# A change to a kernel

A Trainium2 kernel in Tile for eight cores. Each change is traced through the code before it is run; then its result is given, and at the end why.

## The inputs

From the reference program:

~~~python
kernel_name = 'mk_prb_d1_jaxref_r4_2107a5'
_drawn_inputs = setup_float32
def setup_float32(seed: int=0):
    np.random.seed(seed)
    _w = jnp.asarray
    def _L0_attn_setup():
        import jax, jax.numpy as jnp
        import numpy as np
        DIM = 256
        HEADS = 16
        HEAD_DIM = DIM // HEADS
        DECAY = 0.95
        EPS = 1e-05
        def _decay_mask(S, dtype):
            idx = jnp.arange(S)
            diff = (idx[:, None] - idx[None, :]).astype(jnp.float32)
            mask = jnp.where(diff >= 0, jnp.exp(diff * np.log(DECAY)), 0.0)
            return mask.astype(dtype)
        key = jax.random.key(0)
        ks = jax.random.split(key, 11)
        B, S, D = (2, 512, DIM)
        s = 1.0 / np.sqrt(D)
        inp = {'x': jax.random.normal(ks[0], (B, S, D), dtype=jnp.float32), 'Wq': jax.random.normal(ks[1], (D, D), dtype=jnp.float32) * s, 'bq': jnp.zeros((D,), jnp.float32), 'Wk': jax.random.normal(ks[2], (D, D), dtype=jnp.float32) * s, 'bk': jnp.zeros((D,), jnp.float32), 'Wv': jax.random.normal(ks[3], (D, D), dtype=jnp.float32) * s, 'bv': jnp.zeros((D,), jnp.float32), 'Wo': jax.random.normal(ks[4], (D, D), dtype=jnp.float32) * s, 'bo': jnp.zeros((D,), jnp.float32), 'gamma': jnp.ones((D,), jnp.float32), 'beta': jnp.zeros((D,), jnp.float32)}
        return inp
    _L0_attn_in = _L0_attn_setup()
    def _L0_ffn_setup():
        import jax, jax.numpy as jnp
        import numpy as np
        NUM_EXPERTS = 8
        EXPERT_CAPACITY = 2.0
        key = jax.random.key(0)
        k1, k2, k3, k4 = jax.random.split(key, 4)
        B, T, C, H, E = (4, 1024, 256, 1024, NUM_EXPERTS)
        x = jax.random.normal(k1, (B, T, C), jnp.float32)
        gate_w = jax.random.normal(k2, (C, E), jnp.float32) * 0.02
        w1 = jax.random.normal(k3, (E, C, H), jnp.float32) * 0.02
        w2 = jax.random.normal(k4, (E, H, C), jnp.float32) * 0.02
        return {'x': x, 'gate_w': gate_w, 'w1': w1, 'w2': w2}
    _L0_ffn_in = _L0_ffn_setup()
    _d = {'L0_attn_x': _L0_attn_in['x'], 'L0_attn_Wq': _L0_attn_in['Wq'], 'L0_attn_bq': _L0_attn_in['bq'], 'L0_attn_Wk': _L0_attn_in['Wk'], 'L0_attn_bk': _L0_attn_in['bk'], 'L0_attn_Wv': _L0_attn_in['Wv'], 'L0_attn_bv': _L0_attn_in['bv'], 'L0_attn_Wo': _L0_attn_in['Wo'], 'L0_attn_bo': _L0_attn_in['bo'], 'L0_attn_gamma': _L0_attn_in['gamma'], 'L0_attn_beta': _L0_attn_in['beta'], 'L0_ffn_gate_w': _L0_ffn_in['gate_w'], 'L0_ffn_w1': _L0_ffn_in['w1'], 'L0_ffn_w2': _L0_ffn_in['w2']}
    _x0 = _d['L0_attn_x']
    _d['L0_attn_x'] = jax.random.normal(jax.random.fold_in(jax.random.key(0), 1), (32, 512, 256), dtype=_x0.dtype)
    del _x0
    return _d
def setup_float32(seed=0):
    import zlib
    import numpy as np
    out = dict(_drawn_inputs(seed))
    spreads = {'L0_attn_bq': (0.0, 0.1),
     'L0_attn_bk': (0.0, 0.1),
     'L0_attn_bv': (0.0, 0.1),
     'L0_attn_bo': (0.0, 0.8),
     'L0_attn_gamma': (1.0, 0.2),
     'L0_attn_beta': (0.0, 0.1)}
    factors = {'L0_ffn_gate_w': 3.37, 'L0_ffn_w1': 2.975, 'L0_ffn_w2': 2.904}
    for name, (base, spread) in spreads.items():
        noise = np.random.default_rng([zlib.crc32(name.encode()), seed]).standard_normal(out[name].shape)
        drawn = base * np.exp(spread * noise) if base else spread * noise
        out[name] = jnp.asarray(drawn.astype(out[name].dtype))
    for name, factor in factors.items():
        out[name] = (out[name] * factor).astype(out[name].dtype)
    return out
def setup_inputs():
    return {k: jnp.asarray(v).astype(jnp.bfloat16) for k, v in setup_float32(0).items()}
~~~

## The kernel

This version passes the check below.

~~~python
import numpy as np
import concourse.bass as bass
from concourse import mybir
from concourse.libnrt import (
    PhysicalAddress,
    get_dma_mask_from_physical,
    logical_to_physical_core_id,
)
FP32 = mybir.dt.float32
BF16 = mybir.dt.bfloat16
FP16 = mybir.dt.float16
U16 = mybir.dt.uint16
U32 = mybir.dt.uint32
I32 = mybir.dt.int32
ALU = mybir.AluOpType
ACTF = mybir.ActivationFunctionType
AX = mybir.AxisListType
B = 4
S = 512
D = 256
E = 8
HID = 1024
DECAY = 0.95
EPS = 1e-5
def input_shard_spec():
    return {"L0_attn_x": (("core_a", "core_b", "hbm"), None, None)}
def _constants():
    k = np.arange(128)
    cols = {}
    cols["ident"] = np.eye(128)
    j, i = k[:, None], k[None, :]
    cols["tri"] = np.where(i >= j, DECAY ** (-(j + 1.0)), 0.0)
    blk = (j // 16 == i // 16).astype(np.float64)
    cols["bd"] = blk
    cols["grp"] = blk / 16.0
    cols["l16"] = (j % 16 == i % 16).astype(np.float64)
    cols["gq"] = np.broadcast_to(DECAY ** (i + 1.0), (128, 128))
    cols["rm"] = 2.0 * (j // 16 == np.arange(8)[None, :])
    cols["even"] = ((k // 16) % 2 == 0).astype(np.float64)[:, None]
    cols["odd"] = ((k // 16) % 2 == 1).astype(np.float64)[:, None]
    cols["gk"] = (DECAY ** (127.0 - k))[:, None]
    cols["gj"] = (DECAY ** (-(k + 1.0)))[:, None]
    cols["seg"] = np.where(k % 64 >= 32, 256.0, 0.0)[:, None]
    cols["mhalf"] = np.full((128, 16), -0.5)
    offs, parts, n = {}, [], 0
    for name, a in cols.items():
        offs[name] = (n, n + a.shape[1])
        n += a.shape[1]
        parts.append(a)
    return np.ascontiguousarray(np.concatenate(parts, axis=1).astype(np.float32)), offs
def kernel(tc, ins, outs):
    nc = tc.nc
    out = outs[0]
    x = ins["L0_attn_x"]
    mm = nc.tensor.matmul
    V, A, G, T = nc.vector, nc.scalar, nc.gpsimd, nc.tensor
    table, offs = _constants()
    const_dram = nc.inline_tensor(table, name="kconst")
    from contextlib import ExitStack
    with ExitStack() as es:
        one = es.enter_context(tc.sbuf_pool(name="one", bufs=1))
        wk = es.enter_context(tc.sbuf_pool(name="wk", bufs=2))
        ps = es.enter_context(tc.psum_pool(name="ps", bufs=1))
        dr = es.enter_context(tc.tile_pool(name="dr", bufs=1, space=bass.MemoryType.DRAM))
        recv = dr.tile([B, 7, S, D], BF16, name="recv")
        SCAT = [8, 8, 4, 4]
        NACC = [2, 2, 1, 1]
        accs = [[dr.tile([S, D], FP32, name=f"acc{b}{n}") for n in range(NACC[b])] for b in range(B)]
        cc = es.enter_context(tc.collective(replica_groups=[list(range(8))], shared_outs=[recv[:]], sems=7))
        xs = []
        for b in range(B):
            t = one.tile([128, 4, D], BF16, name=f"x{b}")
            nc.sync.dma_start(out=t[:], in_=x[b].rearrange("(c p) d -> p c d", p=128))
            xs.append(t)
        gate = one.tile([128, 2, E], BF16, name="gate")
        nc.sync.dma_start(out=gate[:], in_=ins["L0_ffn_gate_w"].rearrange("(k p) e -> p k e", p=128))
        cst = one.tile([128, table.shape[1]], FP32, name="cst")
        nc.sync.dma_start(out=cst[:], in_=const_dram[:])
        def C(name):
            lo, hi = offs[name]
            return cst[:, lo:hi]
        wq = one.tile([128, 2, D], BF16, name="wq")
        wkv = one.tile([128, 2, 2, D], BF16, name="wkv")
        wo = one.tile([128, 2, D], BF16, name="wo")
        nc.sync.dma_start(out=wq[:], in_=ins["L0_attn_Wq"].rearrange("(k p) d -> p k d", p=128))
        nc.sync.dma_start(out=wkv[:, :, 0, :], in_=ins["L0_attn_Wk"].rearrange("(k p) d -> p k d", p=128))
        nc.sync.dma_start(out=wkv[:, :, 1, :], in_=ins["L0_attn_Wv"].rearrange("(k p) d -> p k d", p=128))
        nc.sync.dma_start(out=wo[:], in_=ins["L0_attn_Wo"].rearrange("(k p) d -> p k d", p=128))
        vec_b = one.tile([128, 5, 2], BF16, name="vec_b")
        for n, key in enumerate(("bq", "bk", "bo", "gamma", "beta")):
            nc.sync.dma_start(out=vec_b[:, n, :], in_=ins["L0_attn_" + key].rearrange("(h p) -> p h", p=128))
        vec = one.tile([128, 5, 2], FP32, name="vec")
        bkv = one.tile([128, 2, D], BF16, name="bkv")
        nc.sync.dma_start(out=bkv[:, 0, :], in_=ins["L0_attn_bk"][:].partition_broadcast(128))
        nc.sync.dma_start(out=bkv[:, 1, :], in_=ins["L0_attn_bv"][:].partition_broadcast(128))
        w1 = one.tile([128, E, 2, HID], BF16, name="w1")
        w2 = one.tile([128, E, 8, D], BF16, name="w2")
        for e in range(E):
            nc.sync.dma_start(out=w1[:, e], in_=ins["L0_ffn_w1"][e].rearrange("(k p) h -> p k h", p=128))
            nc.sync.dma_start(out=w2[:, e], in_=ins["L0_ffn_w2"][e].rearrange("(k p) d -> p k d", p=128))
        zero = wk.tile([128, 4, D], FP32, name="base", bufs=3)
        G.memset(zero[:], 0.0)
        for b in range(B):
            if NACC[b] < 2:
                continue
            nc.sync.dma_start(out=accs[b][1].rearrange("(c p) d -> p c d", p=128), in_=zero[:])
        idb = one.tile([128, 128], BF16, name="idb")
        G.memset(idb[:], 1.0)
        G.affine_select(idb[:], idb[:], [[1, 128]], ALU.is_equal, 0.0, base=0, channel_multiplier=-1)
        warm = one.tile([128, 1], FP32, name="warm")
        V.memset(warm[:], 1.0)
        A.activation(warm[:], warm[:], ACTF.Sqrt)
        eps = one.tile([128, 1], FP32, name="eps")
        V.memset(eps[:], EPS)
        l16 = one.tile([128, 128], FP16, name="l16")
        G.tensor_copy(l16[:], C("l16"))
        tok = one.tile([128, 512], FP16, name="tok")
        G.iota(tok[:], [[1, 512]], base=0, channel_multiplier=0, allow_small_or_imprecise_dtypes=True)
        onesb = one.tile([128, 128], BF16, name="onesb")
        V.memset(onesb[:], 1.0)
        bkm = one.tile([128, 2, 2], FP32, name="bkm")
        bkg = one.tile([128, D], FP32, name="bkg")
        vp_bufs = []
        for n in range(8):
            t = one.tile([128, 8, 3, 16], BF16, name=f"vp{n}")
            G.memset(t[:], 0.0)
            vp_bufs.append(t)
        def mmtile(shape, dt=FP32, tag="mm", bufs=4, name="mmt"):
            return ps.tile(shape, dt, tag=tag, name=name, bufs=bufs)
        st = one.tile([128, 2, 2, B, 6], FP32, name="st")
        mv = one.tile([128, 2, 2, B, 2], FP32, name="mv")
        mvf = mv[:].rearrange("p h s b t -> p (h s b) t")
        sd = one.tile([128, 2, 2, B], FP32, name="sd")
        rstd4 = one.tile([128, 2, 2, B], FP32, name="rstd")
        rstd = rstd4[:].rearrange("p h s b -> p (h s b)")
        nt = one.tile([128, 2, 2, B], FP32, name="nt")
        gp = ps.tile([128, 16, E], FP32, name="gp", tag="o", bufs=2)
        xnT = [None] * B
        xTs = [None] * B
        def raw_transpose(b):
            tp = mmtile([128, 2, S], BF16)
            for k in range(2):
                for c in range(4):
                    T.transpose(tp[:, k, c * 128:(c + 1) * 128], xs[b][:, c, k * 128:(k + 1) * 128], idb[:])
            xT = wk.tile([128, 2, S], BF16, name="ynT")
            A.copy(xT[:], tp[:])
            xTs[b] = xT
        def gates(b):
            for c in range(4):
                sl = (c % 2) * 8 + (c // 2) * 4 + b
                for k in range(2):
                    mm(gp[:, sl, :], xTs[b][:, k, c * 128:(c + 1) * 128], gate[:, k, :], start=k == 0, stop=k == 1)
        def stats(b):
            for c in range(4):
                V.bn_stats(st[:, c % 2, c // 2, b, :], xs[b][:, c, :])
            for c in range(4):
                V.bn_aggr(mv[:, c % 2, c // 2, b, :], st[:, c % 2, c // 2, b, :])
        def rstds(bs):
            r0, n0, v0 = rstd4[:, :, :, bs], nt[:, :, :, bs], mv[:, :, :, bs, 1]
            A.activation(sd[:, :, :, bs], v0, ACTF.Sqrt, bias=eps[:])
            yield
            V.reciprocal(r0, sd[:, :, :, bs])
            V.tensor_tensor(n0, r0, r0, ALU.mult)
            V.scalar_tensor_tensor(n0, v0, EPS, n0, ALU.add, ALU.mult)
            V.tensor_scalar(n0, n0, -0.5, 1.5, ALU.mult, ALU.add)
            V.tensor_tensor(r0, r0, n0, ALU.mult)
            yield
        xns = [None] * B
        def center(b):
            xns[b] = one.tile([128, 4, D], BF16, name=f"xn{b}")
            for c in range(4):
                sl = (c % 2) * 8 + (c // 2) * 4 + b
                V.tensor_scalar(xns[b][:, c, :], xs[b][:, c, :], mvf[:, sl, 0:1], rstd[:, sl:sl + 1],
                                ALU.subtract, ALU.mult)
                yield
        def normalize(b):
            tp2 = mmtile([128, 2, S], BF16, name="tp")
            for k in range(2):
                for c in range(4):
                    T.transpose(tp2[:, k, c * 128:(c + 1) * 128], xns[b][:, c, k * 128:(k + 1) * 128], idb[:])
            t = one.tile([128, S, 2], BF16, name=f"xnT{b}")
            A.copy(t[:].rearrange("p s k -> p k s"), tp2[:])
            xnT[b] = t
        def run(g):
            for _ in g:
                pass
        gsum = one.tile([128, E], FP32, name="gsum")
        ET = mybir.EngineType
        with tc.manual_schedule(engines={ET.PE, ET.DVE, ET.Activation}):
            raw_transpose(0)
            stats(0)
            g0 = rstds(slice(0, 1))
            next(g0)
            raw_transpose(1)
            gates(0)
            stats(1)
            next(g0)
            raw_transpose(2)
            gates(1)
            run(center(0))
            normalize(0)
            stats(2)
            raw_transpose(3)
            gates(2)
            stats(3)
            g1 = rstds(slice(1, 4))
            next(g1)
            gs_ps = mmtile([128, E], tag="o", bufs=2)
            gates(3)
            for k in range(2):
                mm(gs_ps[:], onesb[:], gate[:, k, :], start=k == 0, stop=k == 1)
            A.activation(warm[:], warm[:], ACTF.Exp)
            V.tensor_copy(vec[:], vec_b[:])
            V.tensor_scalar(bkm[:, 0, :], vec[:, 1, :], C("even"), None, ALU.mult)
            V.tensor_scalar(bkm[:, 1, :], vec[:, 1, :], C("odd"), None, ALU.mult)
            V.tensor_scalar(bkg[:], bkv[:, 0, :], C("gk"), None, ALU.mult)
            V.tensor_copy(gsum[:], gs_ps[:])
            next(g1)
        def bc(ap, n):
            return ap.unsqueeze(2).to_broadcast([128, 16, n])
        t1 = one.tile([128, 16, E], FP32, name="t1")
        t2 = one.tile([128, 16, E], FP32, name="t2")
        p = one.tile([128, 16, E], FP32, name="p")
        sm = one.tile([128, 16], FP32, name="sm")
        mean = one.tile([128, 16], FP32, name="mean")
        V.tensor_copy(mean[:], mvf[:, :, 0])
        V.tensor_tensor(t1[:], bc(mean[:], E), gsum[:].unsqueeze(1).to_broadcast([128, 16, E]), ALU.mult)
        V.tensor_tensor(t2[:], gp[:], t1[:], ALU.subtract)
        V.tensor_tensor(t1[:], t2[:], bc(rstd, E), ALU.mult)
        V.tensor_reduce(sm[:], t1[:], axis=AX.X, op=ALU.max)
        V.tensor_tensor(t2[:], t1[:], bc(sm[:], E), ALU.subtract)
        A.activation(t1[:], t2[:], ACTF.Exp)
        A.activation(warm[:], t1[:, 0, 0:1], ACTF.Gelu)
        sm2 = one.tile([128, 16], FP32, name="sm2")
        V.tensor_reduce(sm2[:], t1[:], axis=AX.X, op=ALU.add)
        rc = one.tile([128, 16], FP32, name="rc")
        V.reciprocal(rc[:], sm2[:])
        V.tensor_tensor(p[:], t1[:], bc(rc[:], E), ALU.mult)
        gq4 = C("gq").unsqueeze(1).to_broadcast([128, 4, 128])
        tri4 = C("tri").unsqueeze(1).to_broadcast([128, 4, 128])
        bd2 = C("bd").unsqueeze(1).to_broadcast([128, 2, 128])
        count = [0]
        heads = [None] * B
        def after(inst, earlier, sync):
            kind = mybir.DependencyClass.Sync if sync else mybir.DependencyClass.NoSync
            tc.add_manual_dep(inst.ins, earlier.ins.name,
                              mybir.DependencyInfo(kind, mybir.DependencyReason.DATA), reason="group of array tiles")
        def together(group, ready):
            for inst in ready:
                after(group[0], inst, True)
            for a, b in zip(group, group[1:]):
                after(b, a, False)
        def project(b, light):
            xt = xnT[b]
            q = wk.tile([128, 2, S], BF16, name="q")
            ke = wk.tile([128, 2, S], BF16, name="ke")
            ko = wk.tile([128, 2, S], BF16, name="ko")
            for h in range(2):
                t = mmtile([128, S], name="qk")
                for k in range(2):
                    mm(t[:], wq[:, k, h * 128:(h + 1) * 128], xt[:, :, k], start=k == 0, stop=k == 1)
                V.scalar_tensor_tensor(
                    q[:, h, :].rearrange("p (c i) -> p c i", c=4),
                    t[:].rearrange("p (c i) -> p c i", c=4),
                    vec[:, 0, h:h + 1], gq4, ALU.add, ALU.mult)
                yield
                t = mmtile([128, S], name="qk")
                for k in range(2):
                    mm(t[:], wkv[:, k, 0, h * 128:(h + 1) * 128], xt[:, :, k], start=k == 0, stop=k == 1)
                A.activation(ke[:, h, :], t[:], ACTF.Identity, bias=bkm[:, 0, h:h + 1], scale=C("even"))
                A.activation(ko[:, h, :], t[:], ACTF.Identity, bias=bkm[:, 1, h:h + 1], scale=C("odd"))
            vps, states = [], [None]
            def rows(c):
                cs = slice(c * 128, (c + 1) * 128)
                t = mmtile([128, 2, D], name="kvn")
                lo = 0 if c < 3 else 1
                for k in range(2):
                    mm(t[:, lo:, :], xt[:, cs, k], wkv[:, k, lo:, :], start=k == 0, stop=k == 1 and not light)
                if light:
                    mm(t[:, lo:, :], onesb[0:1, :], bkv[0:1, lo:, :], start=False, stop=True)
                vp = vp_bufs[count[0] % 8]
                count[0] += 1
                vps.append(vp)
                kn = wk.tile([128, D], BF16, name="kn", bufs=3) if c < 3 else None
                if light:
                    A.copy(vp[:, :, 0::2, :], t[:, 1, :].rearrange("p (g t e) -> p g t e", t=2, e=16))
                    if c < 3:
                        A.activation(kn[:], t[:, 0, :], ACTF.Copy, scale=C("gk"))
                else:
                    V.tensor_tensor(
                        vp[:, :, 0::2, :],
                        t[:, 1, :].rearrange("p (g t e) -> p g t e", t=2, e=16),
                        bkv[:, 1, :].rearrange("p (g t e) -> p g t e", t=2, e=16),
                        ALU.add)
                    yield
                    if c < 3:
                        V.scalar_tensor_tensor(kn[:], t[:, 0, :], C("gk"), bkg[:], ALU.mult, ALU.add)
                        yield
                return kn
            def state(c, kn):
                kv = mmtile([128, 2, 128], name="kv")
                for h in range(2):
                    mm(kv[:, h, :], kn[:, h * 128:(h + 1) * 128],
                       vps[c][:, h * 4:h * 4 + 4, 0::2, :], start=True, stop=True)
                new = wk.tile([128, 2, 128], BF16, name="sbd", bufs=6)
                if c == 0:
                    V.tensor_tensor(new[:], kv[:], bd2, ALU.mult)
                    yield
                else:
                    tmp = wk.tile([128, 2, 128], FP32, name="kvm")
                    V.tensor_tensor(tmp[:], kv[:], bd2, ALU.mult)
                    yield
                    V.scalar_tensor_tensor(new[:], states[c][:], float(DECAY ** 128), tmp[:], ALU.mult, ALU.add)
                    yield
                states.append(new)
            nxt = yield from rows(0)
            for c in range(3):
                cur, nxt = nxt, (yield from rows(c + 1))
                yield from state(c, cur)
            heads[b] = (q, ke, ko, vps, states)
        outs_T = [None] * B
        def attend(b, light, between={}):
            q, ke, ko, vps, states = heads[b]
            aT = wk.tile([128, 2, S], BF16, name="aT")
            outs_T[b] = aT
            tag, nb = ("e", 2) if light else ("mm", 4)
            scored = []
            def scores(c):
                cs = slice(c * 128, (c + 1) * 128)
                sT = wk.tile([128, 4, 4, 128], BF16, name="sT", bufs=3)
                sc = [mmtile([128, 4, 128], name="sc") for _ in range(4)]
                group = []
                for n in range(4):
                    h, par = n // 2, n % 2
                    kk = ko if par else ke
                    for r in range(4):
                        rs = slice(32 * r, 32 * r + 32)
                        group.append(mm(sc[r][:, n, :], kk[rs, h, cs], q[rs, h, cs], start=True, stop=True))
                together(group, scored)
                scored.clear()
                masked = []
                for r in range(4):
                    if not light:
                        scored.append(V.tensor_tensor(sT[:, r], sc[r][:], tri4, ALU.mult))
                        masked.append(scored[-1])
                    else:
                        scored.append(A.activation(sT[:, r], sc[r][:], ACTF.Copy, scale=C("gj")))
                        masked.append(G.affine_select(sT[:, r], sT[:, r], [[0, 4], [1, 128]], ALU.is_ge, 0.0,
                                                      base=0, channel_multiplier=-1))
                return sT, masked
            def values(c, sT, masked):
                cs = slice(c * 128, (c + 1) * 128)
                at = mmtile([128, 2, 128], FP32, tag, nb, "at")
                group = []
                for h in range(2):
                    if c > 0:
                        for r in range(4):
                            rs = slice(32 * r, 32 * r + 32)
                            group.append(mm(at[rs, h, :], states[c][:, h, rs], q[:, h, cs], start=True, stop=False))
                    for par in range(2):
                        for r in range(4):
                            rs = slice(32 * r, 32 * r + 32)
                            w = vps[c][:, h * 4 + r, par:par + 2, :].rearrange("p t e -> p (t e)")
                            group.append(mm(at[rs, h, :], w, sT[:, r, h * 2 + par, :],
                                            start=(c == 0 and par == 0), stop=par == 1))
                together(group, masked)
                A.copy(aT[:, :, cs], at[:])
            nxt = scores(0)
            for c in range(4):
                cur, nxt = nxt, scores(c + 1) if c < 3 else None
                values(c, *cur)
                for f in between.get(c, ()):
                    f()
        def finish(b):
            aT = outs_T[b]
            mv2 = wk.tile([128, 2, 2], FP32, name="mv2")
            yts = []
            for h in range(2):
                t = mmtile([128, S], name="yt")
                for k in range(2):
                    mm(t[:], wo[:, k, h * 128:(h + 1) * 128], aT[:, k, :], start=k == 0, stop=k == 1)
                s6 = wk.tile([128, 6], FP32, name="s6")
                V.bn_stats(s6[:], t[:])
                V.bn_aggr(mv2[:, h, :], s6[:])
                ysb = wk.tile([128, S], FP32, name="ysb", bufs=2)
                A.copy(ysb[:], t[:])
                yts.append(ysb)
            me = wk.tile([128, 2, 2], FP32, name="me")
            sq = wk.tile([128, 2], FP32, name="sq")
            V.tensor_tensor(me[:, 0, :], mv2[:, :, 0], vec[:, 2, :], ALU.add)
            V.tensor_tensor(sq[:], me[:, 0, :], me[:, 0, :], ALU.mult)
            V.tensor_tensor(me[:, 1, :], mv2[:, :, 1], sq[:], ALU.add)
            gps = mmtile([128, 4])
            mm(gps[:], C("grp"), me[:].rearrange("p a b -> p (a b)"), start=True, stop=True)
            gm = wk.tile([128, 2, 2], FP32, name="gm")
            V.tensor_copy(gm[:], gps[:].rearrange("p (a b) -> p a b", a=2))
            gv = wk.tile([128, 2], FP32, name="gv")
            V.tensor_tensor(gv[:], gm[:, 0, :], gm[:, 0, :], ALU.mult)
            V.scalar_tensor_tensor(gv[:], gm[:, 1, :], EPS, gv[:], ALU.add, ALU.subtract)
            gr = wk.tile([128, 2], FP32, name="gr")
            gi = wk.tile([128, 2], I32, name="gi")
            V.tensor_scalar(gi[:], gv[:].bitcast(I32), 1, None, ALU.logical_shift_right)
            V.tensor_scalar(gr[:].bitcast(I32), gi[:], -1.0, float(0x5F3759DF), ALU.mult, ALU.add)
            for _ in range(3):
                gt = wk.tile([128, 2], FP32, name="gt")
                V.tensor_tensor(gt[:], gr[:], gr[:], ALU.mult)
                V.scalar_tensor_tensor(gt[:], gt[:], -0.5, gv[:], ALU.mult, ALU.mult)
                V.scalar_tensor_tensor(gr[:], gt[:], 1.5, gr[:], ALU.add, ALU.mult)
            ga = wk.tile([128, 2], FP32, name="ga")
            gb = wk.tile([128, 2], FP32, name="gb")
            V.tensor_tensor(ga[:], gr[:], vec[:, 3, :], ALU.mult)
            V.tensor_tensor(gb[:], vec[:, 2, :], gm[:, 0, :], ALU.subtract)
            V.tensor_tensor(gb[:], gb[:], ga[:], ALU.mult)
            V.tensor_tensor(gb[:], gb[:], vec[:, 4, :], ALU.add)
            yn = wk.tile([128, 2, S], BF16, name="ynT")
            for h in range(2):
                V.tensor_scalar(yn[:, h, :], yts[h][:], ga[:, h:h + 1], gb[:, h:h + 1], ALU.mult, ALU.add)
            base = wk.tile([128, 4, D], FP32, name="base", bufs=3)
            for j in range(2):
                ob = ps.tile([128, 2, D], FP32, name="ob", tag="o", bufs=2)
                for n in range(4):
                    c, h = 2 * j + n // 2, n % 2
                    mm(ob[:, n // 2, h * 128:(h + 1) * 128], yn[:, h, c * 128:(c + 1) * 128], idb[:],
                       start=n == 0, stop=n == 3, skip_group_check=True)
                V.tensor_tensor(base[:, 2 * j:2 * j + 2, :], ob[:], xs[b][:, 2 * j:2 * j + 2, :], ALU.add)
            nc.sync.dma_start(out=accs[b][0].rearrange("(c p) d -> p c d", p=128), in_=base[:])
        att = [project(0, True), center(1), center(2), center(3)]
        def step():
            while att:
                try:
                    next(att[0])
                    return
                except StopIteration:
                    att.pop(0)
        pt_ps = mmtile([64, 2, 128], tag="o", bufs=2)
        pf = p[:].rearrange("p (h s) e -> p h (s e)", h=2)
        for hf in range(2):
            T.transpose(pt_ps[:, hf, :], pf[:, hf, :], C("ident"))
        work = [one.tile([64, 256], FP32, name=f"work{n}") for n in range(3)]
        vals = one.tile([64, 16, 8], FP32, name="vals")
        idxu = one.tile([64, 16, 8], U32, name="idxu")
        idxf = one.tile([64, 16, 8], FP32, name="idxf")
        with tc.manual_schedule(engines={ET.DVE}):
            cur = pt_ps[:].rearrange("p h t -> p (h t)")
            for r in range(16):
                V.max(vals[:, r, :], cur)
                step()
                if r < 15:
                    nxt = work[r % 3][:]
                    V.match_replace(nxt, vals[:, r, :], cur, -1.0)
                V.max_index(idxu[:, r, :], vals[:, r, :], cur)
                cur = nxt
            V.tensor_scalar(idxf[:], idxu[:], C("seg")[0:64], None, ALU.add)
        vf = vals[:].rearrange("p r e -> p (r e)")
        xf = idxf[:].rearrange("p r e -> p (r e)")
        vir = one.tile([64, 2, 128], FP32, name="vir")
        V.tensor_copy(vir[:, 0, :], vf[:, ::-1])
        V.tensor_copy(vir[:, 1, :], xf[:, ::-1])
        mg = mmtile([128, 4, 64], tag="o", bufs=2)
        for n, t in enumerate((vf, xf, vir[:, 0, :], vir[:, 1, :])):
            T.transpose(mg[:, n, :], t, C("ident")[0:64, 0:64])
        ms = one.tile([128, 4, 64], FP32, name="ms")
        V.tensor_copy(ms[:], mg[:])
        va, ia, vb, ib = ms[:, 0, 0:32], ms[:, 1, 0:32], ms[:, 2, 32:64], ms[:, 3, 32:64]
        pv = one.tile([128, 32], FP32, name="pv")
        ix = one.tile([128, 32], FP32, name="ix")
        sel = one.tile([128, 32], FP32, name="sel")
        dif = one.tile([128, 32], FP32, name="dif")
        V.tensor_tensor(sel[:], va, vb, ALU.is_ge)
        V.tensor_tensor(dif[:], ia, ib, ALU.subtract)
        V.tensor_tensor(dif[:], dif[:], sel[:], ALU.mult)
        V.tensor_tensor(ix[:], dif[:], ib, ALU.add)
        V.tensor_tensor(pv[:], va, vb, ALU.max)
        ixu = one.tile([128, 32], U32, name="ixu")
        rr = one.tile([128, 32, 8], FP16, name="rr")
        iw_ps = mmtile([128, 32, 8], tag="o", bufs=2)
        iw = one.tile([128, 32, 8], U16, name="iw")
        for lo, hi in ((0, 8), (8, 32)):
            n = hi - lo
            V.tensor_tensor(
                rr[:, lo:hi, :],
                ix[:, lo:hi].unsqueeze(2).to_broadcast([128, n, 8]),
                C("rm").unsqueeze(1).to_broadcast([128, n, 8]),
                ALU.mult,
            )
            mm(iw_ps[:, lo:hi, :].rearrange("p a b -> p (a b)"), l16[:],
               rr[:, lo:hi, :].rearrange("p a b -> p (a b)"), start=True, stop=True)
            V.tensor_copy(iw[:, lo:hi, :], iw_ps[:, lo:hi, :])
        V.tensor_copy(ixu[:], ix[:])
        outb = [None] * B
        pieces = {0: [(0, 0, 4)], 1: [(1, 0, 4)], 2: [(2, 0, 4)], 3: [(3 + c, c, c + 1) for c in range(4)]}
        out_r = out.rearrange("(c b) t d -> c b t d", b=B)
        def send(b):
            for arm in tc.SwitchCoreId([mybir.EngineType.Pool, mybir.EngineType.SP], n=256):
                rank = arm.logical % 8
                base = arm.logical - rank
                phys = [logical_to_physical_core_id(base + r, arm.node_id_4, trn_type="TRN2") for r in range(8)]
                if rank == 0:
                    if b == 0:
                        cc.wait_entry_barrier(synchronizes=[recv[:]])
                    inc = sum(bin(get_dma_mask_from_physical(phys[r], phys[0])).count("1") for r in range(1, 8))
                    todo = pieces[b] + [None]
                    for i, own in enumerate(todo):
                        if own:
                            _, c0, c1 = own
                            nc.sync.dma_start(
                                out=out_r[0, b, c0 * 128:c1 * 128, :].rearrange("(c p) d -> p c d", p=128),
                                in_=outb[b][:, c0:c1, :])
                        if i:
                            n, c0, c1 = todo[i - 1]
                            src = recv[b, :, c0 * 128:c1 * 128, :]
                            cc.wait_inc(cc.sems[n], inc, acquire=[src])
                            nc.sync.dma_start(out=out_r[1:8, b, c0 * 128:c1 * 128, :], in_=src)
                else:
                    pa = PhysicalAddress.from_phys(phys[0], node_id=arm.node_id_4)
                    mask = get_dma_mask_from_physical(phys[rank], phys[0])
                    for n, c0, c1 in pieces[b]:
                        cc.remote_dma(
                            recv[b, rank - 1, c0 * 128:c1 * 128, :].rearrange("(c p) d -> p c d", p=128),
                            outb[b][:, c0:c1, :],
                            remote_sem=cc.sems[n],
                            pid=pa.pnc, routing_id=pa.rid, dma_engine_mask=mask)
        gathered = []
        def gather(n):
            for _ in range(n):
                be = len(gathered)
                if be == B * E:
                    return
                xin = wk.tile([128, 128, 2], BF16, name="xin", bufs=16)
                G.indirect_copy(xin[:], xnT[be // E][:], iw[:, be, :], i_know_this_is_slow=True)
                gathered.append(xin)
        def experts(b):
            last = b == B - 1
            xins = gathered[b * E:b * E + E]
            hTs, ys = {}, {}
            scat = SCAT[b]
            def up(e):
                hT = wk.tile([128, 8, 128], BF16, name="hT", bufs=3)
                for half in range(2):
                    hp = ps.tile([128, 4, 128], FP32, name="hp", tag="e", bufs=2)
                    for c in range(4):
                        hc = half * 4 + c
                        for k in range(2):
                            mm(hp[:, c, :], w1[:, e, k, hc * 128:(hc + 1) * 128], xins[e][:, :, k], start=k == 0, stop=k == 1)
                    A.activation(hT[:, half * 4:half * 4 + 4, :], hp[:], ACTF.Gelu)
                hTs[e] = hT
            def down(e):
                yp = ps.tile([128, D], FP32, name="yp", tag="e", bufs=2)
                for hc in range(8):
                    mm(yp[:], hTs[e][:, hc, :], w2[:, e, hc, :], start=hc == 0, stop=hc == 7)
                be = b * E + e
                y = wk.tile([128, D], BF16, name="y", bufs=12)
                if e < scat:
                    A.activation(y[:], yp[:], ACTF.Copy, scale=pv[:, be:be + 1])
                    G.indirect_dma_start(
                        out=accs[b][e % NACC[b]][:, :], out_offset=bass.IndirectOffsetOnAxis(ap=ixu[:, be:be + 1], axis=0),
                        in_=y[:], in_offset=None, compute_op=ALU.add)
                else:
                    A.copy(y[:], yp[:])
                ys[e] = y
            pts = {}
            obs = []
            def spread(e):
                be = b * E + e
                pt = wk.tile([128, S], BF16, name="pt", bufs=4)
                V.tensor_scalar(pt[:], tok[:], ix[:, be:be + 1], pv[:, be:be + 1], ALU.is_equal, ALU.mult)
                pts[e] = pt
            def combine(e):
                if not obs:
                    obs.extend(ps.tile([128, 2, D], FP32, name="ob", tag="o", bufs=2) for _ in range(2))
                spread(e)
                for c in range(4):
                    mm(obs[c // 2][:, c % 2, :], pts[e][:, c * 128:(c + 1) * 128], ys[e][:],
                       start=e == scat and c % 2 == 0, stop=e == E - 1 and c % 2 == 1, skip_group_check=True)
            def read_back():
                t = [wk.tile([128, 4, D], FP32, name="base", bufs=3) for _ in range(NACC[b])]
                for n in range(NACC[b]):
                    nc.sync.dma_start(out=t[n][:], in_=accs[b][n].rearrange("(c p) d -> p c d", p=128))
                return t
            o = one.tile([128, 4, D], BF16, name=f"outb{b}")
            outb[b] = o
            back = None
            for e in range(E + 2):
                if e < E:
                    up(e)
                if 1 <= e < E + 1:
                    down(e - 1)
                    if not last:
                        gather(1)
                    if e == scat:
                        back = read_back()
                        if len(back) > 1 and scat < E:
                            V.tensor_tensor(back[0][:], back[0][:], back[1][:], ALU.add)
                    if b and e == 4:
                        send(b - 1)
                if not last and scat <= e - 2:
                    combine(e - 2)
            if last:
                for e in range(scat, E):
                    spread(e)
                for c in range(4):
                    t = ps.tile([128, D], FP32, name="obc", tag="o", bufs=2)
                    for e in range(scat, E):
                        mm(t[:], pts[e][:, c * 128:(c + 1) * 128], ys[e][:], start=e == scat, stop=e == E - 1)
                    V.tensor_tensor(o[:, c, :], t[:], back[0][:, c, :], ALU.add)
                send(b)
            elif scat < E:
                for j in range(2):
                    V.tensor_tensor(o[:, 2 * j:2 * j + 2, :], obs[j][:], back[0][:, 2 * j:2 * j + 2, :], ALU.add)
            elif len(back) > 1:
                V.tensor_tensor(o[:], back[0][:], back[1][:], ALU.add)
            else:
                V.tensor_copy(o[:], back[0][:])
        for g in att:
            run(g)
        with tc.manual_schedule(engines={ET.Pool}):
            attend(0, True, {2: [lambda: normalize(1)]})
            gather(8)
            run(project(1, False))
            gather(4)
            finish(0)
            attend(1, False)
            normalize(2)
            finish(1)
            experts(0)
            run(project(2, False))
            attend(2, False)
            normalize(3)
            finish(2)
            experts(1)
            run(project(3, False))
            attend(3, False)
            finish(3)
            experts(2)
            experts(3)
~~~

## The check

Each version is built for the chip and then run in the instruction-level simulator with its race detector on. The run must end, and the outputs must be finite and agree with the reference within bounds. A version can fail by a data race, a semaphore race, a deadlock, NaN or inf, wrong values, a read of memory that it has not written, or a refusal by the build. The simulator fills memory that was never written with NaN and refuses most reads of bytes that still belong to an earlier tile. Tile gives a tile its slot at its first write; tiles of one tag take their slots in the order in which the code first writes them, while other ready work may be reordered; a deadlock over slots is found when the kernel is built.

## Change 1, to the kernel above

~~~diff
--- before.py
+++ after.py
@@ -63,7 +63,7 @@
         ps = es.enter_context(tc.psum_pool(name="ps", bufs=1))
         dr = es.enter_context(tc.tile_pool(name="dr", bufs=1, space=bass.MemoryType.DRAM))
         recv = dr.tile([B, 7, S, D], BF16, name="recv")
-        SCAT = [8, 8, 4, 4]
+        SCAT = [8, 8, 4, 0]
         NACC = [2, 2, 1, 1]
         accs = [[dr.tile([S, D], FP32, name=f"acc{b}{n}") for n in range(NACC[b])] for b in range(B)]
         cc = es.enter_context(tc.collective(replica_groups=[list(range(8))], shared_outs=[recv[:]], sems=7))
@@ -319,6 +319,7 @@
                 yield from state(c, cur)
             heads[b] = (q, ke, ko, vps, states)
         outs_T = [None] * B
+        bases = [None] * B
         def attend(b, light, between={}):
             q, ke, ko, vps, states = heads[b]
             aT = wk.tile([128, 2, S], BF16, name="aT")
@@ -423,7 +424,9 @@
                     mm(ob[:, n // 2, h * 128:(h + 1) * 128], yn[:, h, c * 128:(c + 1) * 128], idb[:],
                        start=n == 0, stop=n == 3, skip_group_check=True)
                 V.tensor_tensor(base[:, 2 * j:2 * j + 2, :], ob[:], xs[b][:, 2 * j:2 * j + 2, :], ALU.add)
-            nc.sync.dma_start(out=accs[b][0].rearrange("(c p) d -> p c d", p=128), in_=base[:])
+            if SCAT[b]:
+                nc.sync.dma_start(out=accs[b][0].rearrange("(c p) d -> p c d", p=128), in_=base[:])
+            bases[b] = base
         att = [project(0, True), center(1), center(2), center(3)]
         def step():
             while att:
@@ -521,6 +524,7 @@
                             remote_sem=cc.sems[n],
                             pid=pa.pnc, routing_id=pa.rid, dma_engine_mask=mask)
         gathered = []
+        RB = 7
         def gather(n):
             for _ in range(n):
                 be = len(gathered)
@@ -575,11 +579,11 @@
             def read_back():
                 t = [wk.tile([128, 4, D], FP32, name="base", bufs=3) for _ in range(NACC[b])]
                 for n in range(NACC[b]):
-                    nc.sync.dma_start(out=t[n][:], in_=accs[b][n].rearrange("(c p) d -> p c d", p=128))
+                    (nc.scalar if last else nc.sync).dma_start(out=t[n][:], in_=accs[b][n].rearrange("(c p) d -> p c d", p=128))
                 return t
             o = one.tile([128, 4, D], BF16, name=f"outb{b}")
             outb[b] = o
-            back = None
+            back = [] if scat else [bases[b]]
             for e in range(E + 2):
                 if e < E:
                     up(e)
@@ -587,11 +591,11 @@
                     down(e - 1)
                     if not last:
                         gather(1)
-                    if e == scat:
+                    if not back and (e == RB if last else e == scat):
                         back = read_back()
                         if len(back) > 1 and scat < E:
                             V.tensor_tensor(back[0][:], back[0][:], back[1][:], ALU.add)
-                    if b and e == 4:
+                    if b and e == 1:
                         send(b - 1)
                 if not last and scat <= e - 2:
                     combine(e - 2)
~~~

### Trace

1. The diff, hunk by hunk.
 - `SCAT` for batch 3 goes from 4 to 0. This reaches `scat` in `experts(3)`: the scatter branch, the `spread` loop, the `obc` accumulation and tags `y`, `pt`, `o`.
 - `bases` is a new Python list of four entries.
 - `finish` stores `base` to `accs[b][0]` only if `SCAT[b]`, and keeps the tile in `bases[b]` (tag `base`, 3 bufs).
 - `RB = 7` is a new constant.
 - `read_back` issues from `nc.scalar` for the last batch.
 - `back` starts as `[]`, or as `[bases[b]]` when `scat` is 0.
 - The read-back condition changes, and `send(b - 1)` moves from e == 4 to e == 1.

2. Does `back` exist before each use? For b = 0 and 1, `scat` is 8 and `back` is `[]`. At e = 8 the test `1 <= e < E + 1` holds and `e == scat`, so two tiles are read; the final `V.tensor_tensor(o[:], back[0][:], back[1][:], ALU.add)` finds both. For b = 2, e = 4 reads one tile, and the final add uses `back[0]`. For b = 3, `back` is non-empty from the start, so `not back` is false at every e. `read_back` never runs there, and `RB` and the ScalarE-queue DMA are dead code. All four cases have their operand.

3. Who writes `bases[3]`, and does the slot survive? `finish(3)` writes both halves with `V.tensor_tensor(base[:, 2 * j:2 * j + 2, :], ob[:], xs[b]...)` before `experts(2)` and `experts(3)` are written. Tag `base` sees, in order: zero, finish 0, finish 1, two for experts 0, finish 2, two for experts 1, finish 3, one for experts 2. With three slots, finish 3's tile holds one until the end and experts 2's tile takes another. Nothing later asks for the tag. FP32 [128, 4, 256] has the same shape and meaning as the accumulator contents did, so `back[0][:, c, :]` is a right operand.

4. Is `accs[3][0]` read without a write? The store is skipped as `SCAT[3]` is 0. The scatter runs only under `if e < scat`, which is `e < 0`, never true. The read-back is skipped by step 2. The buffer is neither written nor read.

5. Does the earlier `send` read unfinished data? `send(b - 1)` at e = 1 of `experts(b)` reads `outb[b - 1]`, whose writes are all in the code of `experts(b - 1)`, finished in code order. Tile orders the DMA behind those VectorE writes. On rank 0, the SP queue now meets `cc.wait_inc(cc.sems[n], inc, acquire=[src])` sooner; what it waits for comes from ranks 1 to 7, whose sends wait on nothing later on rank 0. Semaphores still follow `pieces`: 0, 1, 2, then 3 to 6 from the last `send(3)`, one increment source set each. No new sharing of a semaphore arises.

6. Tag `y` has 12 bufs. In `experts(3)` all eight now go through `A.copy(y[:], yp[:])` and are all held for the closing `obc` loops. Tile 24 + e takes whichever slot of the tag is free, which may be that of tile 12 + e. Tiles 12 to 15 are scatter inputs of batch 1, and tiles 16 to 19 are scatter inputs of batch 2; none depends on batch 3. Eight live tiles fit in 12.

7. Tag `pt` has 4 bufs: `pt = wk.tile([128, S], BF16, name="pt", bufs=4)`. The last batch runs, before any matmul:
 `for e in range(scat, E): spread(e)`
 In the code before, e was 4 to 7: four tiles in four slots. Now e is 0 to 7: eight tiles. For batch 2, `combine` spreads and consumes one tile at a time (e = 4 to 7), so its four release on their own matmuls.
 Can tile 4 of batch 3 get a slot? Tiles 0, 1, 2 and 3 take the four slots that batch 2 frees. Tile 4's first write, `V.tensor_scalar(pt[:], tok[:], ...)`, needs one of those tiles released. Tile e is read by `mm(t[:], pts[e][:, c * 128:(c + 1) * 128], ys[e][:], ...)` for each c from 0 to 3, so any of the first four is released only after its c = 3 matmul.

8. Could PE reach those c = 3 matmuls without tile 4? Around this code only Pool is under manual schedule, so a reordering of PE work has to be considered. The c loop writes `t = ps.tile([128, D], FP32, name="obc", tag="o", bufs=2)`, one `o` slot per c. With two slots, c = 0 and c = 1 may start. The tile of c = 2 needs c = 0's or c = 1's tile released, and c = 3 needs another earlier one released.
 Release of c = 0 needs `V.tensor_tensor(o[:, 0, :], t[:], back[0][:, 0, :], ALU.add)`, which reads a sum that includes e = 7, hence `pts[7]`, hence a slot that only opens after one of tiles 0 to 3 is done with c = 3.
 The circle is: pt 4 waits for a release among pt 0 to 3; that waits for a c = 3 matmul; that waits for an `o` slot; that waits for c = 0's or c = 1's evacuation; that waits for the e = 4 to 7 matmuls; those wait for pt 4 to 7. No reordering breaks it, as every link is a data or slot dependency. In plain code order it is shorter still: c = 0, e = 4 waits for pt 4 while c = 3, e = 0 stands behind it.

9. Does the arithmetic itself hold otherwise? `start=e == scat` is e = 0 and `stop` is e = 7, an eight-term group into a [128, 256] FP32 tile of 1 KiB, within one bank; `spread` applies the weight `pv` once and `A.copy` leaves `y` unscaled. The values would be sound if the loop could run. No new operand breaks an engine rule: VectorE reads one PSUM tensor and one SBUF tensor in the `obc` add, and the Trainium skill's PSUM page limits VectorE to at most one PSUM tensor input.

10. Weighing: the read-back, the `base` lifetime, the sends and the `y` slots close. The `pt` tag does not: eight tiles are demanded live together from four slots, on every core and every schedule. The forecast is a cycle over slots, found when the kernel is built, before any run could show a race or a value.

Verdict before the run: it deadlocks (chance of passing: 3 in 100).

### Result

The version deadlocked.

~~~text
concourse.bass_interp.DeadlockException: Deadlock detected!
Tile pt_4033 (needed by I-4034, InstTensorScalarPtr from kernel.py::570) is waiting for a slot of tag 'pt' (without tag= or offset=, a tile's tag is its name) of pool 'wk' (bufs=4); all of that tag's slots are held by pt_4025, pt_4027, pt_4029, pt_4031.
Tile obc_4061 (needed by I-4062, InstMatmult from kernel.py::608) is waiting for a slot of tag 'o' of pool 'ps' (bufs=2); all of that tag's slots are held by obc_4041, obc_4051.
If the tiles on a line above must be live at the same time, raise bufs= for their tag or give some of them another tag.
Core 0, ins I-4036, InstTensorScalarPtr from kernel.py::570 deadlocked waiting for instruction I-4034, InstTensorScalarPtr from kernel.py::570 to start in instruction I-4036
Core 0, ins I-4038, InstTensorScalarPtr from kernel.py::570 deadlocked waiting for instruction I-4036, InstTensorScalarPtr from kernel.py::570 to start in instruction I-4038
Core 0, ins I-4046, InstMatmult from kernel.py::608 deadlocked waiting for instruction I-4034, InstTensorScalarPtr from kernel.py::570 to complete in instruction I-4046
Core 0, ins I-4047, InstMatmult from kernel.py::608 deadlocked waiting for instruction I-4036, InstTensorScalarPtr from kernel.py::570 to complete in instruction I-4047
Core 0, ins I-4047, InstMatmult from kernel.py::608 deadlocked waiting for instruction I-4046, InstMatmult from kernel.py::608 to start in instruction I-4047
Core 0, ins I-4048, InstMatmult from kernel.py::608 deadlocked waiting for instruction I-4047, InstMatmult from kernel.py::608 to start in instruction I-4048
Core 0, ins I-4049, InstMatmult from kernels/tile_own_6811c
~~~

## Trying a fix

Steps 7 and 8 found it. `pt_4033` is the fifth `pt` tile of batch 3, its four slots held by `pt_4025` to `pt_4031`; `obc_4061` is the c = 2 tile, its `o` slots held by `obc_4041` and `obc_4051`. The closing loops need eight live `pt` slots.

~~~diff
--- before.py
+++ after.py
@@ -567,5 +567,5 @@
             def spread(e):
                 be = b * E + e
-                pt = wk.tile([128, S], BF16, name="pt", bufs=4)
+                pt = wk.tile([128, S], BF16, name="pt", bufs=8)
                 V.tensor_scalar(pt[:], tok[:], ix[:, be:be + 1], pv[:, be:be + 1], ALU.is_equal, ALU.mult)
                 pts[e] = pt
~~~

Eight slots let all eight spreads finish before any `obc` matmul must release one, so c = 0 completes and frees its `o` slot. The cost is 4 x 1024 = 4096 bytes per partition. The printed tiles add up to about 207744 bytes before it and 211840 after, against roughly 212992 usable, so space is tight and is the main risk. Tag `y` still holds its eight live tiles in twelve slots, and no second cycle appears. Chance of passing: 85 in 100.

The patched version passed the check.

The run confirms that eight `pt` slots close the cycle for the check and that the larger tag fits; the byte totals themselves remain a hand count, and the version was not run on a chip. The patch cures the fault and adds no order. It gives up 4096 bytes per partition and no part of the change. The read-back with `RB` stays dead code. No other printed place needs mending.

## Why change 1 failed

A tile cannot be written until its tag has a free slot, and a slot is freed only after the last use of the tile that holds it; the message states the wait. A loop that fills a tag before the loop that reads it therefore needs a slot for every tile it fills, unless all the reads of an earlier tile can be done without the tiles that still wait. Here they cannot: each `obc` sum takes all eight `pt` tiles, and only two sums can be open at once. Before the change, `SCAT[3]` of 4 kept that number equal to `bufs=4`; that count alone protected the `spread` loop.

On a chip. The build stops while the instructions are being ordered, so no program exists and nothing reaches a chip.

The trace in hindsight. The forecast was right. Step 7 decided it by counting eight `spread` tiles against four `pt` slots, and step 8 closed the circle through the two `o` slots and ruled out a rescue by reordering PE work.

Step 6 holds in its count: with eight `y` tiles per batch, tiles 24 to 31 fit in twelve slots, and tiles 12 to 19 are all of them scatter inputs.

Step 5 is loose where "the SP queue now meets `cc.wait_inc(cc.sems[n], inc, acquire=[src])` sooner". That call only declares the coming count and holds no engine; what waits is the later DMA on `nc.sync` that reads `src`. The step's conclusion is not changed by this.

The failing build never reached the sends or the values. The patched version keeps `if b and e == 1:`, the skipped store of `accs[3][0]` and `bases[3]` as the operand of the closing add, and passed with them together, as steps 3 to 5 and 9 expected.

To carry over. When a constant lengthens a loop that fills tiles of one tag before another loop reads them all, count the tiles live together against that tag's `bufs`, and follow the reader's own slots as well.
